# Start-up reordering: input DMA order, phase-angle work shared with the Pool engine, batched expert scales, and a new prologue order on the Vector and Scalar engines

A Trainium2 kernel in raw Bass, reviewed for correctness before it was run.

## The reference

~~~python
import numpy as np
import jax
import jax.numpy as jnp
def _softmax(x, axis=-1):
    return jax.nn.softmax(x, axis=axis)
def _gelu(x):
    return jax.nn.gelu(x, approximate=True)
def _silu(x):
    return jax.nn.silu(x)
def _sigmoid(x):
    return jax.nn.sigmoid(x)
def _layernorm(x, axis=-1, eps=1e-05):
    m = jnp.mean(x, axis=axis, keepdims=True)
    v = jnp.var(x, axis=axis, keepdims=True)
    return (x - m) / jnp.sqrt(v + eps)
def _scatter_add(tgt, idx, src, axis=0):
    return tgt.at[idx].add(src)
def _segment_sum(src, seg, n):
    return jax.ops.segment_sum(src, seg, n)
kernel_name = 'mk_early_fusion_embed_d1_tok_img4096_r4_97c338'
def setup_inputs(seed: int=0):
    np.random.seed(seed)
    _w = jnp.asarray
    def _rec_inputs():
        import jax
        import jax.numpy as jnp
        _rk = jax.random.key(seed)
        x = -0.0043416 + 0.998921 * jax.random.normal(jax.random.fold_in(_rk, 1), (64, 64, 64, 2), jnp.float32)
        x_txt = jax.random.randint(jax.random.fold_in(_rk, 51), (64, 32), 0, 32027, jnp.int32)
        return (x, x_txt)
    x, x_txt = _rec_inputs()
    def _L0_tok_setup():
        import jax, jax.numpy as jnp
        import numpy as np
        H, N, CH = (64, 64, 1)
        key = jax.random.key(seed)
        k1, k2, k3 = jax.random.split(key, 3)
        A_abslog = jnp.log(jax.random.uniform(k1, (H, N), dtype=jnp.float32, minval=0.5, maxval=0.999))
        A_phase = jax.random.uniform(k2, (H, N), dtype=jnp.float32, minval=-np.pi, maxval=np.pi)
        C = jax.random.normal(k3, (CH, H, N, 2), dtype=jnp.float32)
        return {'A_abslog': A_abslog, 'A_phase': A_phase, 'C': C, 'L': 1024}
    _L0_tok_all = _L0_tok_setup()
    _L0_tok_in = {k: v for k, v in _L0_tok_all.items() if k in ('A_abslog', 'A_phase')}
    del _L0_tok_all
    def _L0_txt_setup():
        import jax, jax.numpy as jnp
        import numpy as np
        ORIG_VOCAB = 8000
        NEW_VOCAB = 32
        EMBED_DIM = 1024
        BATCH, SEQ = (4, 1024)
        key = jax.random.key(seed)
        k1, k2, k3 = jax.random.split(key, 3)
        input_ids = jax.random.randint(k1, (BATCH, SEQ), 0, ORIG_VOCAB + NEW_VOCAB, dtype=jnp.int64 if jax.config.jax_enable_x64 else jnp.int32)
        orig_table = jax.random.normal(k2, (ORIG_VOCAB, EMBED_DIM), dtype=jnp.float32) * 0.02
        new_table = jax.random.normal(k3, (NEW_VOCAB, EMBED_DIM), dtype=jnp.float32) * 0.02
        return {'input_ids': input_ids, 'orig_table': orig_table, 'new_table': new_table}
    _L0_txt_all = _L0_txt_setup()
    _L0_txt_in = {k: v for k, v in _L0_txt_all.items() if k in ('orig_table', 'new_table')}
    del _L0_txt_all
    def _L0_attn_setup():
        import jax, jax.numpy as jnp
        import numpy as np
        HIDDEN = 1024
        NUM_HEADS = 32
        HEAD_DIM = HIDDEN // NUM_HEADS
        def _fp8_roundtrip(x):
            return x.astype(jnp.float8_e4m3fn).astype(jnp.float32)
        key = jax.random.key(seed)
        ks = jax.random.split(key, 10)
        B, S = (2, 1024)
        hidden_states = jax.random.normal(ks[0], (B, S, HIDDEN), dtype=jnp.float32)
        scale = 0.02
        def lin(kw, kb):
            w = jax.random.normal(kw, (HIDDEN, HIDDEN), dtype=jnp.float32) * scale
            b = jax.random.normal(kb, (HIDDEN,), dtype=jnp.float32) * scale
            return (w, b)
        wq, bq = lin(ks[1], ks[2])
        wk, bk = lin(ks[3], ks[4])
        wv, bv = lin(ks[5], ks[6])
        wl, bl = lin(ks[7], ks[8])
        wq, bq = (_fp8_roundtrip(wq), _fp8_roundtrip(bq))
        wk, bk = (_fp8_roundtrip(wk), _fp8_roundtrip(bk))
        wv, bv = (_fp8_roundtrip(wv), _fp8_roundtrip(bv))
        return {'hidden_states': hidden_states, 'wq': wq, 'bq': bq, 'wk': wk, 'bk': bk, 'wv': wv, 'bv': bv, 'wl': wl, 'bl': bl}
    _L0_attn_all = _L0_attn_setup()
    _L0_attn_in = {k: v for k, v in _L0_attn_all.items() if k in ('wq', 'bq', 'wk', 'bk', 'wv', 'bv', 'wl', 'bl')}
    del _L0_attn_all
    def _L0_ffn_setup():
        import jax, jax.numpy as jnp
        import numpy as np
        E = 8
        R = 8
        DIN = 1024
        DOUT = 1024
        TOP_K = 2
        SCALING = 2.0
        def _moe_lora(xf, gate_W, A, B):
            gate_probs = jax.nn.softmax(xf @ gate_W.T, axis=-1)
            weights, sel = jax.lax.top_k(gate_probs, TOP_K)
            weights = weights / jnp.sum(weights, axis=-1, keepdims=True)
            T = xf.shape[0]
            w_dense = jnp.zeros((T, E), xf.dtype).at[jnp.arange(T)[:, None], sel].add(weights)
            h = jnp.einsum('td,erd->ter', xf, A)
            h = h * (w_dense[:, :, None] * SCALING)
            return jnp.einsum('ter,eor->to', h, B)
        key = jax.random.key(seed)
        k0, k1, k2, k3, k4 = jax.random.split(key, 5)
        x = jax.random.normal(k0, (4, 512, DIN), jnp.float32)
        W_base = jax.random.normal(k1, (DOUT, DIN), jnp.float32) * 0.02
        gate_W = jax.random.normal(k2, (E, DIN), jnp.float32) * 0.02
        A = jax.random.normal(k3, (E, R, DIN), jnp.float32) * 0.02
        B = jax.random.normal(k4, (E, DOUT, R), jnp.float32) * 0.02
        return {'x': x, 'W_base': W_base, 'gate_W': gate_W, 'A': A, 'B': B}
    _L0_ffn_all = _L0_ffn_setup()
    _L0_ffn_in = {k: v for k, v in _L0_ffn_all.items() if k in ('W_base', 'gate_W', 'A', 'B')}
    del _L0_ffn_all
    return {'x': x, 'x_txt': x_txt, 'L0_tok_A_abslog': _L0_tok_in['A_abslog'], 'L0_tok_A_phase': _L0_tok_in['A_phase'], 'L0_txt_orig_table': _L0_txt_in['orig_table'], 'L0_txt_new_table': _L0_txt_in['new_table'], 'L0_attn_wq': _L0_attn_in['wq'], 'L0_attn_bq': _L0_attn_in['bq'], 'L0_attn_wk': _L0_attn_in['wk'], 'L0_attn_bk': _L0_attn_in['bk'], 'L0_attn_wv': _L0_attn_in['wv'], 'L0_attn_bv': _L0_attn_in['bv'], 'L0_attn_wl': _L0_attn_in['wl'], 'L0_attn_bl': _L0_attn_in['bl'], 'L0_ffn_W_base': _L0_ffn_in['W_base'], 'L0_ffn_gate_W': _L0_ffn_in['gate_W'], 'L0_ffn_A': _L0_ffn_in['A'], 'L0_ffn_B': _L0_ffn_in['B']}
def reference(x, x_txt, L0_tok_A_abslog, L0_tok_A_phase, L0_txt_orig_table, L0_txt_new_table, L0_attn_wq, L0_attn_bq, L0_attn_wk, L0_attn_bk, L0_attn_wv, L0_attn_bv, L0_attn_wl, L0_attn_bl, L0_ffn_W_base, L0_ffn_gate_W, L0_ffn_A, L0_ffn_B):
    import jax
    import jax.numpy as jnp
    def _L0_tok_ref(A_abslog, A_phase, C, L):
        import jax, jax.numpy as jnp
        import numpy as np
        H, N, CH = (64, 64, 1)
        A = jnp.exp(A_abslog + 1j * A_phase)
        dtA = jnp.log(A)
        Cc = C[..., 0] + 1j * C[..., 1]
        Cc = Cc * (A - 1.0) / dtA
        t = jnp.arange(L, dtype=jnp.float32)
        K = jnp.exp(dtA[:, :, None] * t)
        K = jnp.einsum('chn,hnl->chl', Cc, K)
        return 2.0 * K.real
    def _L0_txt_ref(input_ids, orig_table, new_table):
        import jax, jax.numpy as jnp
        import numpy as np
        ORIG_VOCAB = 8000
        NEW_VOCAB = 32
        EMBED_DIM = 1024
        BATCH, SEQ = (4, 1024)
        is_new = input_ids >= ORIG_VOCAB
        orig_idx = jnp.where(is_new, 0, input_ids)
        new_idx = jnp.where(is_new, input_ids - ORIG_VOCAB, 0)
        orig_emb = orig_table[orig_idx]
        new_emb = new_table[new_idx]
        return jnp.where(is_new[..., None], new_emb, orig_emb)
    def _L0_attn_ref(hidden_states, wq, bq, wk, bk, wv, bv, wl, bl):
        import jax, jax.numpy as jnp
        import numpy as np
        HIDDEN = 1024
        NUM_HEADS = 32
        HEAD_DIM = HIDDEN // NUM_HEADS
        def _fp8_roundtrip(x):
            return x.astype(jnp.float8_e4m3fn).astype(jnp.float32)
        B, S, E = hidden_states.shape
        H, D = (NUM_HEADS, HEAD_DIM)
        q = (hidden_states @ wq.T + bq).reshape(B, S, H, D)
        k = (hidden_states @ wk.T + bk).reshape(B, S, H, D)
        v = (hidden_states @ wv.T + bv).reshape(B, S, H, D)
        latent = hidden_states @ wl.T + bl
        scores = jnp.einsum('bshd,bstd->bsht', q, k) / np.sqrt(D).astype(np.float32)
        probs = jax.nn.softmax(scores, axis=-1)
        context = jnp.einsum('bsht,bstd->bshd', probs, v).reshape(B, S, E)
        return context
    def _L0_ffn_ref(x, W_base, gate_W, A, B):
        import jax, jax.numpy as jnp
        import numpy as np
        E = 8
        R = 8
        DIN = 1024
        DOUT = 1024
        TOP_K = 2
        SCALING = 2.0
        def _moe_lora(xf, gate_W, A, B):
            gate_probs = jax.nn.softmax(xf @ gate_W.T, axis=-1)
            weights, sel = jax.lax.top_k(gate_probs, TOP_K)
            weights = weights / jnp.sum(weights, axis=-1, keepdims=True)
            T = xf.shape[0]
            w_dense = jnp.zeros((T, E), xf.dtype).at[jnp.arange(T)[:, None], sel].add(weights)
            h = jnp.einsum('td,erd->ter', xf, A)
            h = h * (w_dense[:, :, None] * SCALING)
            return jnp.einsum('ter,eor->to', h, B)
        xf = x.reshape(-1, x.shape[-1])
        out = xf @ W_base.T + _moe_lora(xf, gate_W, A, B)
        return out.reshape(*x.shape[:-1], DOUT)
    h = _L0_tok_ref(L0_tok_A_abslog, L0_tok_A_phase, x, 1024)
    h = jnp.concatenate([h, _L0_txt_ref(x_txt, L0_txt_orig_table, L0_txt_new_table)], axis=1)
    h = h + _L0_attn_ref(_layernorm(h, axis=-1), L0_attn_wq, L0_attn_bq, L0_attn_wk, L0_attn_bk, L0_attn_wv, L0_attn_bv, L0_attn_wl, L0_attn_bl)
    h = h + _L0_ffn_ref(_layernorm(h, axis=-1), L0_ffn_W_base, L0_ffn_gate_W, L0_ffn_A, L0_ffn_B)
    return h
_drawn_inputs = setup_inputs
def setup_inputs(seed=0):
    import zlib
    import numpy as np
    out = dict(_drawn_inputs(seed))
    spreads = {}
    factors = {'L0_attn_bq': 8.0, 'L0_attn_bk': 8.0, 'L0_attn_bv': 2.837}
    for name, (base, spread) in spreads.items():
        noise = np.random.default_rng([zlib.crc32(name.encode()), seed]).standard_normal(out[name].shape)
        drawn = base * np.exp(spread * noise) if base else spread * noise
        out[name] = jnp.asarray(drawn.astype(out[name].dtype))
    for name, factor in factors.items():
        out[name] = (out[name] * factor).astype(out[name].dtype)
    return out
~~~

## The kernel before

This version passed the check below.

Parts that the change does not touch are left out, as marked.

~~~python
from contextlib import ExitStack
import concourse.bass as bass
from concourse import mybir
F32 = mybir.dt.float32
F16 = mybir.dt.float16
I32 = mybir.dt.int32
U32 = mybir.dt.uint32
ALU = mybir.AluOpType
ACT = mybir.ActivationFunctionType
AX = mybir.AxisListType
P = 128
D = 1024
KC = D // P
NHEAD = 32
HD = D // NHEAD
G = P // 32
TQ = P // G
HALF = 512
NE, RANK = 8, 8
NL = NE * RANK
NSSM = 64
NROW = 64
NCH = 64
NA, NB, NI = 16, 16, 4
NM = NA + NB + NI
TW = 2 * NA + 2 * NB + 2 * NI
NIT = 16
SHIFT = 2
NTILE = 3 * NIT
VOCAB_OLD, VOCAB = 8000, 8032
EPS = 1e-5
X_SCALE = 2.0 ** 10
W_TOP = 14
QKV_DOWN = 2.0 ** -21
P_SCALE = 2.0 ** 14
EXP_MASK = 0x7F800000
INV_2PI = 0.15915494309189535
TWO_PI = 6.283185307179586
PI_BELOW = 3.1415925
C1 = 6.28125
C2 = TWO_PI - C1
ROUND = 1.5 * 2.0 ** 23
ROUND10 = 1.5 * 2.0 ** 13
def build_kernel(nc, craw, phase, abslog, consts, ids, table, wq, wk, wv, wb, bias, gate_a, lora_b, out):
    with ExitStack() as ctx:
        def sb(name, shape, dt):
            return ctx.enter_context(nc.sbuf_tensor(name, shape, dt))
        def sem(name):
            return ctx.enter_context(nc.semaphore(name))
# ... lines 50 to 108 left out
        kvT = view(D)
        def stage(c, count=1):
            return area[:, (c + SHIFT) * D:(c + SHIFT + count) * D]
        ga_in, lb_in = diag_words[:, 0:KC * (NE + NL)], diag_words[:, 1024:2048]
        small = [diag_words[:, 2048 + 64 * i:2112 + 64 * i] for i in range(20)]
        ph_in, al_in, ph_w, ph_h, ph_l = small[0:5]
        sm = small[5:17]
        id_in = small[17][:, 0:16].bitcast(I32)
        idt = [small[17][:, 16 + 16 * i:32 + 16 * i] for i in range(2)]
        w_exp = [diag_words[:, 3328 + 256 * i:3584 + 256 * i] for i in range(2)]
        MH = NROW * NM
        assert NROW * TW == 2 * MH and 4 * MH <= (KC + 1) * D
        steps_at = (3 * KC + SHIFT) * D
        ang, cosv, turn, low = (area[:, steps_at + MH * i:steps_at + MH * (i + 1)] for i in range(4))
        tab = area[:, steps_at + 2 * MH:steps_at + 4 * MH].rearrange("p (h w) -> p h w", w=TW)
        expv = area[:, h1_at:h1_at + MH]
        gtmp = [kT2_words[:, 256 * i:256 * (i + 1)] for i in range(4)]
        tab_dram = nc.dram_tensor("power_tables", [P, NROW, TW], F32, kind="Internal").ap()
        pj = [ctx.enter_context(nc.psum_tensor(f"pj{i}", [P, HALF], F32)) for i in range(2)]
        ps_s = ctx.enter_context(nc.psum_tensor("ps_s", [P, D], F32))
        ps_c = ctx.enter_context(nc.psum_tensor("ps_c", [P, D], F32))
        ps_t = ctx.enter_context(nc.psum_tensor("ps_t", [P, D], F32))
        ps_g = ps_s[:, 0:NE + NL]
        ps_hs = ps_s[:, HALF:HALF + NL].bitcast(F16)
        names = """ids_in small_in const_in wq0_in wq1_in wk0_in wk1_in wv0_in wv1_in wb0_in wb1_in tab_out tab_in c_in gather row_out
        c_small c_idx c_ph c_low c_am c_ang c_abs c_exp c_tab c_g amax sumsq allmax allmax2 msq scale whi wlo neg diag0 idnow
        sv_done tokgen_ps h_tok stat1 rstd1 xn1 x1t_ps x1_hi x1_lo
        proj evac biased k_hi k_lo dq_hi dq_lo dv_hi dv_lo
        scores smax_d ssub sexp ssum_d srec_d pnorm pT_d p_hi p_lo
        ctx_ps ctxT resid stat2 rstd2 xn2 x2t_ps x2_hi x2_lo
        gate_ps lg gexp held_v held_p moe_d hs_d hst_ps hst_sb ffn fev pool_c""".split()
        S = {n: sem("s_" + n) for n in names}
        block = ctx.enter_context(nc.Block())
        def load_weight(eng, name, src):
            c, half = KC * "qkvb".index(name), KC // 2
            for k in range(2):
                eng.dma_start(stage(c + half * k, half), src[:, half * D * k:half * D * (k + 1)])\
                    .then_inc(S[f"w{name}{k}_in"], 16)
        @block.sync
        def _(sp):
            sp.dma_start(id_in, ids).then_inc(S["ids_in"], 16)
            sp.dma_start(const_sb[:, :], consts).then_inc(S["const_in"], 16)
            for dst, src in ((ph_in, phase), (al_in, abslog), (biasT[:, :, :], bias), (ga_in, gate_a), (lb_in, lora_b)):
                sp.dma_start(dst, src).then_inc(S["small_in"], 16)
            load_weight(sp, "k", wk)
            load_weight(sp, "v", wv)
            sp.wait_ge(S["c_tab"], 2)
            sp.dma_start(tab_dram, tab).then_inc(S["tab_out"], 16)
            sp.wait_ge(S["tab_out"], 16)
            def load_tok(q):
                sp.dma_start(tab_in.rearrange("p (h w) -> p h w", w=TW),
                             tab_dram[:, bass.ds(2 * q, 2), :]).then_inc(S["tab_in"], 16)
                sp.dma_start(c_in, craw[bass.ds(q, 1), :, :].rearrange("a p e -> p (a e)")).then_inc(S["c_in"], 16)
            load_tok(0)
            load_weight(sp, "b", wb)
            sp.wait_ge(S["sv_done"], 1)
            load_tok(1)
            def step(i, s, last):
                j = 3 * i + s
                if s != 1 and not last:
                    q = 2 * i + (2 if s == 0 else 3)
                    sp.wait_ge(S["sv_done"], q)
                    load_tok(q)
                if not (isinstance(j, int) and j == 0):
                    sp.wait_ge(S["fev"], 2 * j)
                    sp.dma_start(out[bass.ds(P * (j - 1), P), :], h_buf[(s + 2) % 3]).then_inc(S["row_out"], 16)
            for s in range(3):
                step(0, s, False)
# ... lines 177 to 179 left out
            for s in range(3):
                step(NIT - 1, s, True)
            sp.wait_ge(S["fev"], 2 * NTILE)
            sp.dma_start(out[P * (NTILE - 1):P * NTILE, :], h_buf[2]).then_inc(S["row_out"], 16)
            sp.wait_ge(S["row_out"], 16 * NTILE)
        @block.gpsimd
        def _(pool):
            g = nc.gpsimd
            g.memset(neg_half, -0.5)
            g.memset(plus_half, 0.5)
            g.memset(half_pi, 0.5 * 3.141592653589793).then_inc(S["neg"], 1)
            def root_max(name):
                n = "qkvb".index(name)
                pool.wait_ge(S["sumsq"], KC * (n + 1))
                g.partition_all_reduce(root[:, n, :], ssq[:, n, :], P, bass.bass_isa.ReduceOp.max)\
                    .then_inc(S["msq"], 1)
                pool.wait_ge(S["msq"], n + 1)
                g.tensor_tensor(out=root[:, n, :], in0=root[:, n, :], in1=plus_half.broadcast_to([P, KC]), op=ALU.pow)\
                    .then_inc(S["allmax"], 1)
            def gather(i):
                pool.sem_inc(S["held_p"], 1)
                g.tensor_copy(idx_now[:, :], idx_all[:, bass.ds(i, 1)]).then_inc(S["idnow"], 1)
                pool.wait_ge(S["idnow"], i + 1)
                pool.sem_inc(S["held_p"], 1)
                g.indirect_dma_start(h_buf[0], None, table,
                                     bass.IndirectOffsetOnAxis(ap=idx_now[:, :], axis=0),
                                     bounds_check=VOCAB - 1, oob_is_err=False).then_inc(S["gather"], 16)
            def sv_gen(q):
                cr, ci = (c_in[:, 2 * NCH * k:2 * NCH * (k + 1)].rearrange("p (h c) -> p h c", h=2)[:, :, None, :]
# ... lines 209 to 219 left out
                pv4 = prod.rearrange("p (h a b) -> p h a b", h=2, a=NA)
                pool.wait_ge(S["tab_in"], 16 * (q + 1))
                pool.wait_ge(S["c_in"], 16 * (q + 1))
                pool.wait_ge(S["tokgen_ps"], q)
                g.tensor_tensor(out=sm4, in0=cr, in1=p1, op=ALU.mult)
                g.tensor_tensor(out=pr4, in0=ci, in1=p2, op=ALU.mult).then_inc(S["pool_c"], 1)
                pool.wait_ge(S["pool_c"], 3 * q + 1)
                g.tensor_tensor(out=s_mat, in0=s_mat, in1=prod, op=ALU.add)
                g.tensor_tensor(out=vm4, in0=x1, in1=y1, op=ALU.mult).then_inc(S["pool_c"], 1)
                pool.wait_ge(S["pool_c"], 3 * q + 2)
                g.tensor_tensor(out=pv4, in0=x2, in1=y2, op=ALU.mult).then_inc(S["pool_c"], 1)
                pool.wait_ge(S["pool_c"], 3 * q + 3)
                g.tensor_tensor(out=v_mat, in0=v_mat, in1=prod, op=ALU.add).then_inc(S["sv_done"], 1)
            def rstd(n, stat_sem, mv, rs, done):
                pool.wait_ge(S[stat_sem], 2 * n + 2)
                pool.sem_inc(S["held_p"], 1)
                g.tensor_scalar(rs[:, 0:1], mv[:, 1:2], X_SCALE ** -2, EPS * X_SCALE ** -2, ALU.mult, ALU.add)\
                    .then_inc(S[done], 1)
                pool.wait_ge(S[done], 2 * n + 1)
                g.tensor_tensor(out=rs[:, 1:2], in0=rs[:, 0:1], in1=neg_half, op=ALU.pow).then_inc(S[done], 1)
            pool.wait_ge(S["neg"], 1)
            pool.wait_ge(S["c_idx"], 3)
            gather(0)
            def times_m(dst, src):
                return g.tensor_tensor(out=dst.rearrange("p (h m) -> p h m", m=NM),
                                       in0=src[:, :, None].broadcast_to([P, NROW, NM]),
                                       in1=m_list[:, None, :].broadcast_to([P, NROW, NM]), op=ALU.mult)
            pool.wait_ge(S["c_ph"], 1)
            times_m(low, ph_l).then_inc(S["c_low"], 1)
            pool.wait_ge(S["amax"], 1)
            g.partition_all_reduce(gmax[:, 4:10], amax[:, :], P, bass.bass_isa.ReduceOp.max).then_inc(S["allmax2"], 1)
            rstd(0, "stat1", mv1, rs1, "rstd1")
            root_max("q")
            times_m(expv, al_in).then_inc(S["c_am"], 1)
            pool.wait_ge(S["c_exp"], 1)
            cos3, exp3 = (x.rearrange("p (h m) -> p h m", m=NM) for x in (cosv, expv))
            g.tensor_tensor(out=tab[:, :, 0:NA], in0=cos3[:, :, 0:NA], in1=exp3[:, :, 0:NA], op=ALU.mult)\
                .then_inc(S["c_tab"], 1)
            root_max("k")
            pool.wait_ge(S["c_g"], 1)
            g.memset(diag_words, 0.0).then_inc(S["diag0"], 1)
            sv_gen(0)
            root_max("v")
            rstd(1, "stat1", mv1, rs1, "rstd1")
            sv_gen(1)
            root_max("b")
            def step(i, s, last):
                j = 3 * i + s
                pool.wait_ge(S["srec_d"], j + 1)
                p3 = prob.rearrange("p (t g) -> p t g", g=32)
                g.tensor_tensor(out=p3, in0=p3, in1=srec[:, :, None].broadcast_to([P, 32, 32]), op=ALU.mult)\
                    .then_inc(S["pnorm"], 1)
                if s == 1 and not last:
                    pool.wait_ge(S["row_out"], 16 * j)
                    pool.wait_ge(S["gather"], 16 * i + 16)
                    gather(i + 1)
                if s == 0 and not last:
# ... lines 277 to 282 left out
            for s in range(3):
                step(0, s, False)
            with pool.Fori(1, NIT - 1) as i:
                for s in range(3):
                    step(i, s, False)
# ... lines 288 to 290 left out
        def _(dve):
            v = nc.vector
            n_small = [0]
            def chained(ins, name):
                n_small[0] += 1
                ins.then_inc(S[name], 1)
                dve.wait_ge(S[name], n_small[0])
            dve.wait_ge(S["ids_in"], 16)
            v.tensor_scalar(idt[0], id_in, 0.0, float(VOCAB_OLD), ALU.is_lt, ALU.mult).then_inc(S["c_idx"], 1)
            dve.wait_ge(S["c_idx"], 1)
            v.tensor_tensor(idt[1], id_in, idt[0], ALU.add).then_inc(S["c_idx"], 1)
            dve.wait_ge(S["c_idx"], 2)
            v.tensor_scalar(idx_all[:, :], idt[1], 0.0, float(VOCAB - 1), ALU.max, ALU.min).then_inc(S["c_idx"], 1)
            dve.wait_ge(S["const_in"], 16)
            v.tensor_copy(ident16[:, :], ident)
            dve.wait_ge(S["small_in"], 16 * 5)
            def link(ins):
                chained(ins, "c_small")
            link(v.tensor_scalar(sm[0], ph_in, INV_2PI, ROUND, ALU.mult, ALU.add))
            link(v.tensor_scalar(sm[0], sm[0], -ROUND, None, ALU.add))
            link(v.scalar_tensor_tensor(ph_w, sm[0], -C1, ph_in, ALU.mult, ALU.add))
            link(v.scalar_tensor_tensor(ph_w, sm[0], -C2, ph_w, ALU.mult, ALU.add))
            link(v.tensor_scalar(ph_h, ph_w, ROUND10, None, ALU.add))
            link(v.tensor_scalar(ph_h, ph_h, -ROUND10, None, ALU.add))
            v.tensor_tensor(ph_l, ph_w, ph_h, ALU.subtract).then_inc(S["c_ph"], 1)
            dve.wait_ge(S["c_ph"], 1)
            def hm(x):
                return x.rearrange("p (h m) -> p h m", m=NM)
            def per_h(x):
                return x[:, :, None].broadcast_to([P, NROW, NM])
            def angles_a():
                m_b = m_list[:, None, :].broadcast_to([P, NROW, NM])
                link(v.tensor_tensor(hm(ang), per_h(ph_h), m_b, ALU.mult))
                link(v.tensor_tensor(hm(cosv), per_h(ph_w), m_b, ALU.mult))
                link(v.tensor_scalar(turn, cosv, INV_2PI, ROUND, ALU.mult, ALU.add))
                link(v.tensor_scalar(turn, turn, -ROUND, None, ALU.add))
                link(v.scalar_tensor_tensor(ang, turn, -C1, ang, ALU.mult, ALU.add))
            def angles_b():
                dve.wait_ge(S["c_low"], 1)
                link(v.tensor_tensor(ang, ang, low, ALU.add))
                link(v.scalar_tensor_tensor(ang, turn, -C2, ang, ALU.mult, ALU.add))
                v.tensor_scalar(ang, ang, PI_BELOW, -PI_BELOW, ALU.min, ALU.max).then_inc(S["c_ang"], 1)
            def tables():
                dve.wait_ge(S["c_exp"], 1)
                cos3, sin3, exp3 = hm(cosv), hm(ang), hm(expv)
                lo_p, hi_p = slice(0, NSSM), slice(NSSM, P)
                xa, yb, ic, one = slice(0, NA), slice(NA, NA + NB), slice(NA + NB, NM), NA + 1
                link(v.tensor_tensor(sm[1], cos3[:, :, one], exp3[:, :, one], ALU.mult))
                link(v.tensor_scalar(sm[1], sm[1], -1.0, None, ALU.add))
                link(v.tensor_tensor(sm[2], sin3[:, :, one], exp3[:, :, one], ALU.mult))
                link(v.tensor_tensor(sm[3], al_in, al_in, ALU.mult))
                link(v.tensor_tensor(sm[4], ph_w, ph_w, ALU.mult))
                link(v.tensor_tensor(sm[3], sm[3], sm[4], ALU.add))
                link(v.reciprocal(sm[5], sm[3]))
# ... lines 345 to 365 left out
                v.tensor_tensor(tab[lo_p, :, o:o + NB], cos3[lo_p, :, yb], exp3[lo_p, :, yb], ALU.mult)
                v.tensor_tensor(tab[hi_p, :, o:o + NB], sin3[hi_p, :, yb], exp3[hi_p, :, yb], ALU.mult)
                v.tensor_tensor(tab[lo_p, :, o + NB:o + 2 * NB], sin3[lo_p, :, yb], exp3[lo_p, :, yb], ALU.mult)
                v.tensor_tensor(tab[hi_p, :, o + NB:o + 2 * NB], cos3[hi_p, :, yb], exp3[hi_p, :, yb], ALU.mult)
                o = 2 * NA + 2 * NB
                p_c, q_c = slice(o, o + NI), slice(o + NI, o + 2 * NI)
                v.tensor_tensor(tab[lo_p, :, p_c], g4[0][lo_p], g4[1][lo_p], ALU.subtract)
                v.scalar_tensor_tensor(tab[hi_p, :, p_c], g4[2][hi_p], -1.0, g4[3][hi_p], ALU.mult, ALU.subtract)
                v.scalar_tensor_tensor(tab[lo_p, :, q_c], g4[2][lo_p], -1.0, g4[3][lo_p], ALU.mult, ALU.subtract)
                v.tensor_tensor(tab[hi_p, :, q_c], g4[1][hi_p], g4[0][hi_p], ALU.subtract).then_inc(S["c_tab"], 1)
                dve.wait_ge(S["c_tab"], 2)
                dve.sem_inc(S["c_g"], 1)
            def scale_of(k):
                pb, ub, db = (x[:, k:k + 1].bitcast(I32) for x in (pow2, up, down))
                link(v.tensor_scalar(pow2[:, k:k + 1], pow2[:, k:k + 1], 2.0 ** -40, None, ALU.max))
                link(v.tensor_scalar(pb, pb, EXP_MASK, None, ALU.bitwise_and))
                link(v.tensor_scalar(ub, pb, -1.0, float((2 * 127 + W_TOP) << 23), ALU.mult, ALU.add))
                link(v.tensor_scalar(db, pb, float(-(W_TOP << 23)), None, ALU.add))
            def norm_stats(n, slot, mv, w, sem_name):
                for k in range(2):
                    ins = v.bn_stats(stat[:, w, 6 * k:6 * k + 6], h_buf[slot][:, HALF * k:HALF * (k + 1)])
                ins.then_inc(S[sem_name], 1)
                dve.wait_ge(S[sem_name], 2 * n + 1)
                dve.sem_inc(S["held_v"], 1)
                v.bn_aggr(mv[:, :], stat[:, w, :]).then_inc(S[sem_name], 1)
            def norm_apply(n, slot, mv, rs, rsem, done):
                dve.wait_ge(S[rsem], 2 * n + 2)
                v.tensor_scalar(xn, h_buf[slot], mv[:, 0:1], rs[:, 1:2], ALU.subtract, ALU.mult).then_inc(S[done], 1)
            def split_lo(n, xT, hi_sem, lo_sem):
                dve.wait_ge(S[hi_sem], n + 1)
                v.tensor_tensor(xT[:, 1, :, :].rearrange("p k t -> p (k t)"), ps_t[:, :],
                                xT[:, 0, :, :].rearrange("p k t -> p (k t)"), ALU.subtract).then_inc(S[lo_sem], 1)
            def evac(n, u):
                dst = (qT, kvT, kvT)[u // 2].rearrange("p (t b) -> p b t", b=32)[:, 16 * (u % 2):16 * (u % 2) + 16, :]
                dve.wait_ge(S["proj"], 6 * n + u + 1)
                v.transpose(dst, pj[u % 2][:, :].rearrange("p (b t) -> p b t", t=32)).then_inc(S["evac"], 1)
            def add_bias(n, w):
                t3 = (qT, kvT, kvT)[w].rearrange("p (t b) -> p t b", b=32)
                dve.wait_ge(S["evac"], 6 * n + 2 * w + 2)
                v.scalar_tensor_tensor(t3, t3, QKV_DOWN, biasT[:, w, :][:, None, :].broadcast_to([P, 32, 32]),
                                       ALU.mult, ALU.add).then_inc(S["biased"], 1)
            def diag_lo(src, hi_sem, lo_sem, n, quadrants=range(G)):
                for r in quadrants:
                    q = slice(32 * r, 32 * r + 32)
                    dve.wait_ge(S[hi_sem], G * n + r + 1)
                    ins = v.tensor_tensor(diag[q, 1, :, q], src[q, :].rearrange("p (t b) -> p t b", b=32),
                                          diag[q, 0, :, q], ALU.subtract)
                if r == G - 1:
                    ins.then_inc(S[lo_sem], 1)
            def first_norm(n, slot, kind, q):
                if kind == "tok":
                    dve.wait_ge(S["h_tok"], q + 1)
                else:
                    dve.wait_ge(S["gather"], 16 * (q + 1))
                norm_stats(n, slot, mv1, 0, "stat1")
            ga3 = ga_in.rearrange("p (k n) -> p k n", k=KC)
            def magnitudes():
                for k in range(3):
                    v.tensor_reduce(amax[:, k:k + 1], biasT[:, k, :], AX.X, ALU.max, apply_absolute_value=True)
                v.tensor_reduce(amax[:, 3:4], ga3[:, :, 0:NE], AX.XY, ALU.max, apply_absolute_value=True)
                v.tensor_reduce(amax[:, 4:5], ga3[:, :, NE:], AX.XY, ALU.max, apply_absolute_value=True)
                v.tensor_reduce(amax[:, 5:6], lb_in, AX.X, ALU.max, apply_absolute_value=True).then_inc(S["amax"], 1)
            def expert_weights():
                dve.wait_ge(S["allmax2"], 1)
                for k, col in ((4, 7), (5, 8), (6, 9)):
                    link(v.tensor_copy(pow2[:, k:k + 1], gmax[:, col:col + 1]))
                    scale_of(k)
                lb_hi, lb_lo = lb_split[:, 0, :], lb_split[:, 1, :]
                for lo_c, hi_c, k in ((0, NE, 4), (NE, NE + NL, 5)):
                    link(v.tensor_scalar(ga_split[:, 0, :, lo_c:hi_c], ga3[:, :, lo_c:hi_c], up[:, k:k + 1], None, ALU.mult))
                    link(v.scalar_tensor_tensor(ga_split[:, 1, :, lo_c:hi_c], ga3[:, :, lo_c:hi_c], up[:, k:k + 1],
                                                ga_split[:, 0, :, lo_c:hi_c], ALU.mult, ALU.subtract))
                link(v.tensor_scalar(lb_hi, lb_in, up[:, 6:7], None, ALU.mult))
                link(v.scalar_tensor_tensor(lb_lo, lb_in, up[:, 6:7], lb_hi, ALU.mult, ALU.subtract))
            def scale_weight(name):
                n = "qkvb".index(name)
                dve.wait_ge(S["allmax"], n + 1)
                dve.wait_ge(S["allmax2"], 1)
                link(v.tensor_reduce(gmax[:, n:n + 1], root[:, n, :], AX.X, ALU.max))
                if n < 3:
                    link(v.scalar_tensor_tensor(pow2[:, n:n + 1], gmax[:, 4 + n:5 + n], 1.0 / 32, gmax[:, n:n + 1],
                                                ALU.mult, ALU.max))
                else:
                    link(v.tensor_tensor(fac[:, 7:8], pow2[:, 5:6], pow2[:, 6:7], ALU.mult))
                    link(v.scalar_tensor_tensor(pow2[:, n:n + 1], fac[:, 7:8], 128.0, gmax[:, n:n + 1],
                                                ALU.mult, ALU.max))
                scale_of(n)
                if n < 3:
                    ins = v.tensor_scalar(biasT[:, n, :], biasT[:, n, :], up[:, n:n + 1], X_SCALE * QKV_DOWN,
                                          ALU.mult, ALU.mult)
                else:
                    ins = v.tensor_scalar(fac[:, 5:6], down[:, 3:4], 1 / X_SCALE, None, ALU.mult)
                ins.then_inc(S["scale"], 1)
            def weight_lo(name):
                n = "qkvb".index(name)
                for k in range(KC):
                    dve.wait_ge(S["whi"], KC * n + k + 1)
                    v.scalar_tensor_tensor(wsplit[name][:, k, 1, :], stage(KC * n + k), up[:, n:n + 1],
                                           wsplit[name][:, k, 0, :], ALU.mult, ALU.subtract).then_inc(S["wlo"], 1)
            magnitudes()
            angles_a()
            first_norm(0, 0, "text", 0)
            angles_b()
            norm_apply(0, 0, mv1, rs1, "rstd1", "xn1")
            scale_weight("q")
            split_lo(0, x1T, "x1_hi", "x1_lo")
            weight_lo("q")
            expert_weights()
            tables()
            scale_weight("k")
            evac(0, 0)
            weight_lo("k")
            evac(0, 1)
            dve.wait_ge(S["scale"], 1)
            add_bias(0, 0)
            scale_weight("v")
            evac(0, 2)
            evac(0, 3)
            dve.wait_ge(S["scale"], 2)
            add_bias(0, 1)
            dve.wait_ge(S["k_hi"], 1)
            v.tensor_tensor(kT2[:, 1, :], kvT, kT2[:, 0, :], ALU.subtract).then_inc(S["k_lo"], 1)
            weight_lo("v")
            first_norm(1, 1, "tok", 0)
            dve.wait_ge(S["diag0"], 1)
            diag_lo(qT, "dq_hi", "dq_lo", 0)
            dve.wait_ge(S["k_lo"], 1)
            evac(0, 4)
            evac(0, 5)
            dve.wait_ge(S["scale"], 3)
            add_bias(0, 2)
            dve.wait_ge(S["x1t_ps"], 1)
            norm_apply(1, 1, mv1, rs1, "rstd1", "xn1")
            split_lo(1, x1T, "x1_hi", "x1_lo")
            scale_weight("b")
# ... lines 501 to 508 left out
            def ffn_evac(n, slot):
                for k in range(2):
                    hs = h_buf[slot][:, HALF * k:HALF * (k + 1)]
                    dve.wait_ge(S["ffn"], 2 * n + k + 1)
                    v.scalar_tensor_tensor(hs, pj[k][:, :], fac[:, 5:6], hs, ALU.mult, ALU.add).then_inc(S["fev"], 1)
            def step(i, s, last):
                j = 3 * i + s
# ... lines 516 to 522 left out
                dve.wait_ge(S["scores"], j + 1)
                v.tensor_reduce(smax[:, :], sc3, AX.X, ALU.max).then_inc(S["smax_d"], 1)
                dve.wait_ge(S["smax_d"], j + 1)
                v.tensor_tensor(p3, sc3, smax[:, :, None].broadcast_to([P, 32, 32]), ALU.subtract).then_inc(S["ssub"], 1)
                dve.wait_ge(S["sexp"], j + 1)
                v.tensor_reduce(ssum[:, :], p3, AX.X, ALU.add).then_inc(S["ssum_d"], 1)
                dve.wait_ge(S["ssum_d"], 2 * j + 1)
                v.reciprocal(ssum[:, :], ssum[:, :]).then_inc(S["ssum_d"], 1)
# ... lines 531 to 538 left out
                dve.wait_ge(S["p_hi"], j + 1)
                v.tensor_tensor(pT2[:, 1, :], pT, pT2[:, 0, :], ALU.subtract).then_inc(S["p_lo"], 1)
                if more:
                    evac(j + 1, 1)
# ... lines 543 to 552 left out
                dve.wait_ge(S["ctxT"], j + 1)
                v.scalar_tensor_tensor(h_buf[s], pT, fac[:, 4:5], h_buf[s], ALU.mult, ALU.add).then_inc(S["resid"], 1)
                dve.wait_ge(S["resid"], j + 1)
                norm_stats(j, s, mv2, 1, "stat2")
                if more:
                    dve.wait_ge(S["k_hi"], j + 2)
                    v.tensor_tensor(kT2[:, 1, :], kvT, kT2[:, 0, :], ALU.subtract).then_inc(S["k_lo"], 1)
                if make or more:
                    dve.wait_ge(S["x1t_ps"], j + 2)
# ... lines 562 to 586 left out
                mchain(v.tensor_scalar(lg, ps_g[:, 0:NE], fac[:, 6:7], None, ALU.mult))
                v.tensor_reduce(nmx, lg, AX.X, ALU.max, negate=True).then_inc(S["lg"], 1)
                dve.wait_ge(S["gexp"], j + 1)
                mchain(v.reciprocal(rs_, sm1))
# ... lines 591 to 606 left out
                assert cnt[0] == 14
                v.tensor_tensor(hs2[:, 1, :], hsf[:, :], hs2[:, 0, :], ALU.subtract).then_inc(S["hs_d"], 1)
            for s in range(3):
                step(0, s, False)
# ... lines 611 to 617 left out
        def _(act):
            a = nc.scalar
            def sum_squares(name):
                n = "qkvb".index(name)
                for k in range(KC):
                    if k % (KC // 2) == 0:
                        act.wait_ge(S[f"w{name}{k // (KC // 2)}_in"], 16)
                    if KC * n + k > 0:
                        act.wait_ge(S["sumsq"], KC * n + k)
                    a.activation(ps_c[:, :], stage(KC * n + k), ACT.Square,
                                 accum_out=ssq[:, n, k:k + 1]).then_inc(S["sumsq"], 1)
            def weight_hi(name):
                n = "qkvb".index(name)
                act.wait_ge(S["scale"], n + 1)
                for k in range(KC):
                    if KC * n + k >= SHIFT:
                        act.wait_ge(S["wlo"], KC * n + k - SHIFT + 1)
                    a.activation(wsplit[name][:, k, 0, :], stage(KC * n + k), ACT.Copy, scale=up[:, n:n + 1])\
                        .then_inc(S["whi"], 1)
            def h_evac(q, slot, j):
                act.wait_ge(S["tokgen_ps"], q + 1)
                if not (isinstance(j, int) and j == 0):
                    act.wait_ge(S["row_out"], 16 * j)
                a.activation(h_buf[slot], ps_t[:, :], ACT.Copy).then_inc(S["h_tok"], 1)
            def hi_of(n, xT, ready, done, before=None):
                act.wait_ge(S[ready], n + 1)
                if before is not None:
                    act.wait_ge(S["proj"], before)
                a.activation(xT[:, 0, :, :].rearrange("p k t -> p (k t)"), ps_t[:, :], ACT.Copy).then_inc(S[done], 1)
            def diag_hi(src, done):
                for r in range(G):
                    q = slice(32 * r, 32 * r + 32)
                    a.activation(diag[q, 0, :, q], src[q, :].rearrange("p (t b) -> p t b", b=32), ACT.Copy)\
                        .then_inc(S[done], 1)
            load_weight(act, "q", wq)
            sum_squares("q")
            hi_of(0, x1T, "x1t_ps", "x1_hi")
            weight_hi("q")
            act.wait_ge(S["neg"], 1)
            act.wait_ge(S["c_ang"], 1)
            a.activation(cosv, ang, ACT.Abs).then_inc(S["c_abs"], 1)
            act.wait_ge(S["c_abs"], 1)
            a.activation(cosv, cosv, ACT.Sin, scale=-1.0, bias=half_pi)
            a.activation(ang, ang, ACT.Sin)
            act.wait_ge(S["c_am"], 1)
            a.activation(expv, expv, ACT.Exp).then_inc(S["c_exp"], 1)
            sum_squares("k")
            weight_hi("k")
            sum_squares("v")
            act.wait_ge(S["biased"], 2)
            a.activation(kT2[:, 0, :], kvT, ACT.Copy).then_inc(S["k_hi"], 1)
            weight_hi("v")
            act.wait_ge(S["diag0"], 1)
            diag_hi(qT, "dq_hi")
            h_evac(0, 1, 0)
            sum_squares("b")
            hi_of(1, x1T, "x1t_ps", "x1_hi", 6)
            weight_hi("b")
            def step(i, s, last):
                j = 3 * i + s
                more = not (last and s == 2)
                make = s == 0 or not last
                act.wait_ge(S["ssub"], j + 1)
                a.activation(prob, prob, ACT.Exp, scale=fac[:, 3:4]).then_inc(S["sexp"], 1)
                act.wait_ge(S["scores"], j + 1)
                act.wait_ge(S["biased"], 3 * j + 3)
                diag_hi(kvT, "dv_hi")
                if make and s != 1:
                    h_evac(2 * i + 1 + s // 2, (s + 2) % 3, j)
                act.wait_ge(S["pT_d"], j + 1)
                a.activation(pT2[:, 0, :], pT, ACT.Copy).then_inc(S["p_hi"], 1)
                if more:
                    act.wait_ge(S["biased"], 3 * j + 5)
                    a.activation(kT2[:, 0, :], kvT, ACT.Copy).then_inc(S["k_hi"], 1)
                hi_of(j, x2T, "x2t_ps", "x2_hi")
                if more:
                    act.wait_ge(S["ctx_ps"], j + 1)
                    act.wait_ge(S["biased"], 3 * j + 4)
                    diag_hi(qT, "dq_hi")
                if make:
                    hi_of(j + 2, x1T, "x1t_ps", "x1_hi", 6 * j + 12)
                act.wait_ge(S["lg"], j + 1)
                a.activation(moe[:, 8:16], moe[:, 0:8], ACT.Exp, bias=moe[:, 48:49], accum_out=moe[:, 49:50])\
                    .then_inc(S["gexp"], 1)
                act.wait_ge(S["hst_ps"], j + 1)
                a.activation(hsT[:, :], ps_hs, ACT.Copy).then_inc(S["hst_sb"], 1)
            for s in range(3):
# ... lines 705 to 711 left out
        def _(pe):
            t = nc.tensor
            PASSES = ((0, 0), (0, 1), (1, 0))
# ... lines 715 to 722 left out
            def transposes(n, ready, done):
# ... lines 724 to 726 left out
                ins.then_inc(S[done], 1)
            def unit(dst, xT, w, half, stop, chunks=range(KC)):
                for k in chunks:
                    for a, (x, y) in enumerate(PASSES):
# ... lines 731 to 734 left out
            def project(n, u, before=None, chunks=range(KC)):
# ... lines 736 to 745 left out
                if chunks[-1] == KC - 1:
                    ins.then_inc(S["proj"], 1)
            pe.wait_ge(S["const_in"], 16)
            transposes(0, "xn1", "x1t_ps")
            for u in range(6):
                if u == 4:
                    tokgen(0)
                for k in range(KC):
                    pe.wait_ge(S["wlo"], KC * (u // 2) + k + 1)
                    project(0, u, chunks=range(k, k + 1))
            pe.wait_ge(S["h_tok"], 1)
            transposes(1, "xn1", "x1t_ps")
            def step(i, s, last):
# ... lines 759 to 809 left out
                if first:
                    pe.wait_ge(S["wlo"], 4 * KC)
                unit(pj[0][:, :], x2T, wsplit["b"], 0, False)
                if more:
# ... lines 814 to 817 left out
                pe.wait_ge(S["hs_d"], j + 1)
                t.transpose(ps_hs, hs2[:, :, :].rearrange("p s e -> p (s e)"), ident16[:, :]).then_inc(S["hst_ps"], 1)
                unit(pj[1][:, :], x2T, wsplit["b"], 1, False, range(KC - 1, KC))
                pe.wait_ge(S["hst_sb"], j + 1)
# ... lines 822 to 833 left out
def kernel(**inputs):
# ... lines 835 to 869 left out
    aps = [nc.dram_tensor(k, v.shape, mb.dt.from_np(v.dtype), kind="ExternalInput").ap() for k, v in arrays.items()]
    out = nc.dram_tensor("out_rows", (NTILE * P, D), mb.dt.float32, kind="ExternalOutput").ap()
# ... lines 872 to 877 left out
~~~

## The change

The change shortens the prologue before the main loop. The phase input gets its own semaphore and arrives early, `wq` is loaded from the sync queue, and one of the two large angle products moves from the Vector engine to Pool. The three expert scales are computed in one batch with fewer waits. The Vector and Scalar engines take up the query weights and the first projection sooner, and the power tables later.

~~~diff
--- before.py
+++ after.py
@@ -129,10 +129,10 @@
         ps_c = ctx.enter_context(nc.psum_tensor("ps_c", [P, D], F32))
         ps_t = ctx.enter_context(nc.psum_tensor("ps_t", [P, D], F32))
         ps_g = ps_s[:, 0:NE + NL]
         ps_hs = ps_s[:, HALF:HALF + NL].bitcast(F16)
-        names = """ids_in small_in const_in wq0_in wq1_in wk0_in wk1_in wv0_in wv1_in wb0_in wb1_in tab_out tab_in c_in gather row_out
-        c_small c_idx c_ph c_low c_am c_ang c_abs c_exp c_tab c_g amax sumsq allmax allmax2 msq scale whi wlo neg diag0 idnow
+        names = """ids_in ph_in small_in const_in wq0_in wq1_in wk0_in wk1_in wv0_in wv1_in wb0_in wb1_in tab_out tab_in c_in gather row_out
+        c_small c_idx c_ph c_phm c_low c_am c_ang c_abs c_exp c_tab c_g amax sumsq allmax allmax2 msq scale whi wlo neg diag0 idnow
         sv_done tokgen_ps h_tok stat1 rstd1 xn1 x1t_ps x1_hi x1_lo
         proj evac biased k_hi k_lo dq_hi dq_lo dv_hi dv_lo
         scores smax_d ssub sexp ssum_d srec_d pnorm pT_d p_hi p_lo
         ctx_ps ctxT resid stat2 rstd2 xn2 x2t_ps x2_hi x2_lo
@@ -146,10 +146,12 @@
                     .then_inc(S[f"w{name}{k}_in"], 16)
         @block.sync
         def _(sp):
             sp.dma_start(id_in, ids).then_inc(S["ids_in"], 16)
+            sp.dma_start(ph_in, phase).then_inc(S["ph_in"], 16)
             sp.dma_start(const_sb[:, :], consts).then_inc(S["const_in"], 16)
-            for dst, src in ((ph_in, phase), (al_in, abslog), (biasT[:, :, :], bias), (ga_in, gate_a), (lb_in, lora_b)):
+            load_weight(sp, "q", wq)
+            for dst, src in ((al_in, abslog), (biasT[:, :, :], bias), (ga_in, gate_a), (lb_in, lora_b)):
                 sp.dma_start(dst, src).then_inc(S["small_in"], 16)
             load_weight(sp, "k", wk)
             load_weight(sp, "v", wv)
             sp.wait_ge(S["c_tab"], 2)
@@ -244,13 +246,16 @@
                 return g.tensor_tensor(out=dst.rearrange("p (h m) -> p h m", m=NM),
                                        in0=src[:, :, None].broadcast_to([P, NROW, NM]),
                                        in1=m_list[:, None, :].broadcast_to([P, NROW, NM]), op=ALU.mult)
             pool.wait_ge(S["c_ph"], 1)
+            pool.wait_ge(S["const_in"], 16)
+            times_m(cosv, ph_w).then_inc(S["c_phm"], 1)
             times_m(low, ph_l).then_inc(S["c_low"], 1)
+            rstd(0, "stat1", mv1, rs1, "rstd1")
             pool.wait_ge(S["amax"], 1)
             g.partition_all_reduce(gmax[:, 4:10], amax[:, :], P, bass.bass_isa.ReduceOp.max).then_inc(S["allmax2"], 1)
-            rstd(0, "stat1", mv1, rs1, "rstd1")
             root_max("q")
+            pool.wait_ge(S["small_in"], 16 * 4)
             times_m(expv, al_in).then_inc(S["c_am"], 1)
             pool.wait_ge(S["c_exp"], 1)
             cos3, exp3 = (x.rearrange("p (h m) -> p h m", m=NM) for x in (cosv, expv))
             g.tensor_tensor(out=tab[:, :, 0:NA], in0=cos3[:, :, 0:NA], in1=exp3[:, :, 0:NA], op=ALU.mult)\
@@ -300,11 +305,9 @@
             dve.wait_ge(S["c_idx"], 1)
             v.tensor_tensor(idt[1], id_in, idt[0], ALU.add).then_inc(S["c_idx"], 1)
             dve.wait_ge(S["c_idx"], 2)
             v.tensor_scalar(idx_all[:, :], idt[1], 0.0, float(VOCAB - 1), ALU.max, ALU.min).then_inc(S["c_idx"], 1)
-            dve.wait_ge(S["const_in"], 16)
-            v.tensor_copy(ident16[:, :], ident)
-            dve.wait_ge(S["small_in"], 16 * 5)
+            dve.wait_ge(S["ph_in"], 16)
             def link(ins):
                 chained(ins, "c_small")
             link(v.tensor_scalar(sm[0], ph_in, INV_2PI, ROUND, ALU.mult, ALU.add))
             link(v.tensor_scalar(sm[0], sm[0], -ROUND, None, ALU.add))
@@ -320,9 +323,9 @@
                 return x[:, :, None].broadcast_to([P, NROW, NM])
             def angles_a():
                 m_b = m_list[:, None, :].broadcast_to([P, NROW, NM])
                 link(v.tensor_tensor(hm(ang), per_h(ph_h), m_b, ALU.mult))
-                link(v.tensor_tensor(hm(cosv), per_h(ph_w), m_b, ALU.mult))
+                dve.wait_ge(S["c_phm"], 1)
                 link(v.tensor_scalar(turn, cosv, INV_2PI, ROUND, ALU.mult, ALU.add))
                 link(v.tensor_scalar(turn, turn, -ROUND, None, ALU.add))
                 link(v.scalar_tensor_tensor(ang, turn, -C1, ang, ALU.mult, ALU.add))
             def angles_b():
@@ -374,13 +377,14 @@
                 v.scalar_tensor_tensor(tab[lo_p, :, q_c], g4[2][lo_p], -1.0, g4[3][lo_p], ALU.mult, ALU.subtract)
                 v.tensor_tensor(tab[hi_p, :, q_c], g4[1][hi_p], g4[0][hi_p], ALU.subtract).then_inc(S["c_tab"], 1)
                 dve.wait_ge(S["c_tab"], 2)
                 dve.sem_inc(S["c_g"], 1)
-            def scale_of(k):
-                pb, ub, db = (x[:, k:k + 1].bitcast(I32) for x in (pow2, up, down))
-                link(v.tensor_scalar(pow2[:, k:k + 1], pow2[:, k:k + 1], 2.0 ** -40, None, ALU.max))
+            def scale_of(k, count=1):
+                cols = slice(k, k + count)
+                pb, ub, db = (x[:, cols].bitcast(I32) for x in (pow2, up, down))
+                link(v.tensor_scalar(pow2[:, cols], pow2[:, cols], 2.0 ** -40, None, ALU.max))
                 link(v.tensor_scalar(pb, pb, EXP_MASK, None, ALU.bitwise_and))
-                link(v.tensor_scalar(ub, pb, -1.0, float((2 * 127 + W_TOP) << 23), ALU.mult, ALU.add))
+                v.tensor_scalar(ub, pb, -1.0, float((2 * 127 + W_TOP) << 23), ALU.mult, ALU.add)
                 link(v.tensor_scalar(db, pb, float(-(W_TOP << 23)), None, ALU.add))
             def norm_stats(n, slot, mv, w, sem_name):
                 for k in range(2):
                     ins = v.bn_stats(stat[:, w, 6 * k:6 * k + 6], h_buf[slot][:, HALF * k:HALF * (k + 1)])
@@ -426,17 +430,18 @@
                 v.tensor_reduce(amax[:, 4:5], ga3[:, :, NE:], AX.XY, ALU.max, apply_absolute_value=True)
                 v.tensor_reduce(amax[:, 5:6], lb_in, AX.X, ALU.max, apply_absolute_value=True).then_inc(S["amax"], 1)
             def expert_weights():
                 dve.wait_ge(S["allmax2"], 1)
-                for k, col in ((4, 7), (5, 8), (6, 9)):
-                    link(v.tensor_copy(pow2[:, k:k + 1], gmax[:, col:col + 1]))
-                    scale_of(k)
+                link(v.tensor_copy(pow2[:, 4:7], gmax[:, 7:10]))
+                scale_of(4, 3)
                 lb_hi, lb_lo = lb_split[:, 0, :], lb_split[:, 1, :]
-                for lo_c, hi_c, k in ((0, NE, 4), (NE, NE + NL, 5)):
-                    link(v.tensor_scalar(ga_split[:, 0, :, lo_c:hi_c], ga3[:, :, lo_c:hi_c], up[:, k:k + 1], None, ALU.mult))
-                    link(v.scalar_tensor_tensor(ga_split[:, 1, :, lo_c:hi_c], ga3[:, :, lo_c:hi_c], up[:, k:k + 1],
-                                                ga_split[:, 0, :, lo_c:hi_c], ALU.mult, ALU.subtract))
+                cols = ((slice(0, NE), 4), (slice(NE, NE + NL), 5))
+                for c, k in cols:
+                    v.tensor_scalar(ga_split[:, 0, :, c], ga3[:, :, c], up[:, k:k + 1], None, ALU.mult)
                 link(v.tensor_scalar(lb_hi, lb_in, up[:, 6:7], None, ALU.mult))
+                for c, k in cols:
+                    v.scalar_tensor_tensor(ga_split[:, 1, :, c], ga3[:, :, c], up[:, k:k + 1], ga_split[:, 0, :, c],
+                                           ALU.mult, ALU.subtract)
                 link(v.scalar_tensor_tensor(lb_lo, lb_in, up[:, 6:7], lb_hi, ALU.mult, ALU.subtract))
             def scale_weight(name):
                 n = "qkvb".index(name)
                 dve.wait_ge(S["allmax"], n + 1)
@@ -461,24 +466,26 @@
                 for k in range(KC):
                     dve.wait_ge(S["whi"], KC * n + k + 1)
                     v.scalar_tensor_tensor(wsplit[name][:, k, 1, :], stage(KC * n + k), up[:, n:n + 1],
                                            wsplit[name][:, k, 0, :], ALU.mult, ALU.subtract).then_inc(S["wlo"], 1)
+            angles_a()
+            v.tensor_copy(ident16[:, :], ident)
+            first_norm(0, 0, "text", 0)
+            dve.wait_ge(S["small_in"], 16 * 4)
             magnitudes()
-            angles_a()
-            first_norm(0, 0, "text", 0)
-            angles_b()
             norm_apply(0, 0, mv1, rs1, "rstd1", "xn1")
             scale_weight("q")
+            weight_lo("q")
             split_lo(0, x1T, "x1_hi", "x1_lo")
-            weight_lo("q")
+            angles_b()
             expert_weights()
-            tables()
-            scale_weight("k")
             evac(0, 0)
-            weight_lo("k")
             evac(0, 1)
             dve.wait_ge(S["scale"], 1)
             add_bias(0, 0)
+            scale_weight("k")
+            tables()
+            weight_lo("k")
             scale_weight("v")
             evac(0, 2)
             evac(0, 3)
             dve.wait_ge(S["scale"], 2)
@@ -648,21 +655,20 @@
                 for r in range(G):
                     q = slice(32 * r, 32 * r + 32)
                     a.activation(diag[q, 0, :, q], src[q, :].rearrange("p (t b) -> p t b", b=32), ACT.Copy)\
                         .then_inc(S[done], 1)
-            load_weight(act, "q", wq)
             sum_squares("q")
+            weight_hi("q")
             hi_of(0, x1T, "x1t_ps", "x1_hi")
-            weight_hi("q")
+            sum_squares("k")
             act.wait_ge(S["neg"], 1)
             act.wait_ge(S["c_ang"], 1)
             a.activation(cosv, ang, ACT.Abs).then_inc(S["c_abs"], 1)
             act.wait_ge(S["c_abs"], 1)
             a.activation(cosv, cosv, ACT.Sin, scale=-1.0, bias=half_pi)
             a.activation(ang, ang, ACT.Sin)
             act.wait_ge(S["c_am"], 1)
             a.activation(expv, expv, ACT.Exp).then_inc(S["c_exp"], 1)
-            sum_squares("k")
             weight_hi("k")
             sum_squares("v")
             act.wait_ge(S["biased"], 2)
             a.activation(kT2[:, 0, :], kvT, ACT.Copy).then_inc(S["k_hi"], 1)
~~~

## The check

The check is the build for the chip, then a run in the instruction-level simulator with its race detector on. The run must end, and the outputs must be finite and agree with the reference within bounds. The ways it can end:

A. it passes
B. a data race: two accesses to the same memory (SBUF, PSUM or DRAM) that nothing orders, a PSUM bank conflict among them
C. a semaphore race: a wait that different increments can meet, or an increment or clear that is not ordered with a wait and can change what the wait sees
D. deadlock or hang: instructions wait on each other for ever, whether the build finds the cycle, the simulator stops, or the run times out
E. NaN or inf turns up in an output or on the way
F. wrong values: finite, but they differ from the reference by more than the check allows
G. a read of memory that was never written or still holds another tile's data, or an access out of bounds
H. the build refuses the kernel: no space, an operand or instruction that the hardware rules do not allow, or a check of the builder such as low-precision accumulation
I. the chip stops the program with an error

## The review, before the run

**Constants (least trusted place).** Both `ident` and `m_list` appear to be slices of `const_sb`. Their definitions are in omitted lines. However, no visible instruction writes `m_list`, the other small inputs are phase, abslog, bias, gate and lora, and the change adds `pool.wait_ge(S["const_in"], 16)` just before Pool's first use of `m_list`.

The old Vector stream ran `dve.wait_ge(S["const_in"], 16)` before everything that used the constants. The new stream replaces that with `dve.wait_ge(S["ph_in"], 16)`.

The Vector waits up to the first large product are `ids_in` 16, `c_idx` 1 and 2, `ph_in` 16, `c_small` 1 to 6 and `c_ph` 1. None comes from the constants DMA or from anything that waited on it. Next is `angles_a`, whose first instruction is `link(v.tensor_tensor(hm(ang), per_h(ph_h), m_b, ALU.mult))`, and `m_b` is `m_list`.

The wait that would carry `const_in` across through Pool, `dve.wait_ge(S["c_phm"], 1)`, stands one line later. It covers `turn` and the `ident16` copy, but not this read.

The phase DMA is issued ahead of the constants DMA, so its completion proves nothing about the constants. The Trainium skill's "DMA: Bandwidth & Descriptors" says only the full completion semaphore shows that data has landed, and one queue does not order two DMAs.

In time, the constants probably land during the seven small phase instructions, so values may well be right. The write of `const_sb` and the Vector read are still unordered.

**Other cross-engine buffers.**
- `cosv`: Pool writes it and increments `c_phm`; Vector waits before reading. ACT overwrites it only after `c_ang`. Safe.
- `ph_w`, `ph_l`: written before the `c_ph` increment that Pool waits on. Safe.
- `low` and `turn` against `tab`: `angles_b` finishes before `c_ang`, then `c_exp`, then any table write. Safe.
- `al_in`, `biasT`, `ga_in`, `lb_in`: four DMAs give 64, and Vector and Pool both wait for 64. Safe.
- `diag_words` clear: behind `c_g`, after `tables()`, which follows `expert_weights()`. Safe.
- `qT` is now written before `tables()` reads `expv`. `expv` is 2304 words from `h1_at`, and the placement of the views is hidden. This is a smaller doubt.
- `gtmp` in `kT2_words`: `kT2` is first written after `biased` 2, which follows `tables()`. Safe.

**Same-engine chains.** `ub` in `scale_of` no longer has its own wait. The linked `db` instruction follows it on the in-order engine, and `ub` is read only after that. The ga high parts are covered by the link on `lb_hi`. Columns 4:7 from `gmax` 7:10 match the three former copies.

**Deadlock trace.** Pool issues both angle products, then `rstd(0)` waits `stat1` 2. Vector reaches that before `magnitudes()`, needing only `c_phm` and the gather. ACT's `weight_hi("q")` and Vector's `weight_lo("q")` alternate before both turn to `x1T`. ACT runs `hi_of(0)`, then Vector runs `split_lo` and `angles_b`. `sum_squares("k")` brings `sumsq` to 16, then `c_exp` lets Pool reach `root_max("k")`. That raises `allmax` to 2 for `scale_weight("k")`. `evac(0, 0)` and `evac(0, 1)` need only the query weights and x1. No cycle.

**Counts and PSUM.** `scale` still rises in the order q, k, v, b, and `wlo` and `whi` keep their order. `sum_squares` writes `ps_c`, while `hi_of` and `split_lo` use `ps_t` and are ordered by `x1_hi`. `wq0_in` and `wq1_in` each keep one producer, now on the sync queue.

**Numerics.** The arithmetic is unchanged, apart from the cosine-angle product running on Pool.

Chances: A 8%, B 82%, C 1%, D 2%, E 1%, F 3%, G 2%, H 1%, I 0%.

Forecast: B.

## The result

The version failed with a data race.

~~~text
RaceCondition: Single-core race (core 0)
READ(const_sb) without proper synchronization with prior op WRITE(const_sb) that updates s_const_in to 16, but this READ only waited on s_const_in >= 0. The prior op is SDMA packets on HWDGE queue of SP (qSPDynamicHW) engines 0,1,2,3,4,5,6,7,8,9,10,11,12,13,14,15 (#2 on engine 0).
Prior Instruction I-54 :  SP DMACopy out=[dt.float32@const_sb_set:[[172, 128], [1, 172]]] in=[dt.float32@in_consts_set:[[172, 128], [1, 172]]] queue=qSPDynamicHW mode=Copy oob_is_err=True cce_op=AluOpType.bypass single_packet=False ant_dge_precooked=True  update:S[s_const_in]+=16
Current Instruction I-523 : DVE TensorTensor wait:S[s_c_ph]>=1 out=[dt.float32@area_set+26624:[[50064, 128], [1, 2304]]] in=[dt.float32@area_set+39104:[[50064, 128], [1, 64], [0, 36]], dt.float32@const_sb_set:[[172, 128], [0, 64], [1, 36]]] op=AluOpType.mult  update:S[s_c_small]++1
~~~

## The repair

A later version passed the same check. Against the failing version:

~~~diff
--- before.py
+++ after.py
@@ -461,18 +461,19 @@
                 else:
                     ins = v.tensor_scalar(fac[:, 5:6], down[:, 3:4], 1 / X_SCALE, None, ALU.mult)
                 ins.then_inc(S["scale"], 1)
             def weight_lo(name):
                 n = "qkvb".index(name)
                 for k in range(KC):
                     dve.wait_ge(S["whi"], KC * n + k + 1)
                     v.scalar_tensor_tensor(wsplit[name][:, k, 1, :], stage(KC * n + k), up[:, n:n + 1],
                                            wsplit[name][:, k, 0, :], ALU.mult, ALU.subtract).then_inc(S["wlo"], 1)
+            dve.wait_ge(S["const_in"], 16)
             angles_a()
             v.tensor_copy(ident16[:, :], ident)
             first_norm(0, 0, "text", 0)
             dve.wait_ge(S["small_in"], 16 * 4)
             magnitudes()
             norm_apply(0, 0, mv1, rs1, "rstd1", "xn1")
             scale_weight("q")
             weight_lo("q")
             split_lo(0, x1T, "x1_hi", "x1_lo")
~~~

## Why

**The lines.** The old Vector stream held these two lines before any phase arithmetic:

`dve.wait_ge(S["const_in"], 16)`
`v.tensor_copy(ident16[:, :], ident)`

The wait stood beside the identity copy, but it also covered every later Vector read of `const_sb`, including `m_list` in `angles_a`. The change deleted it, put `dve.wait_ge(S["ph_in"], 16)` in its place, and moved the copy below `angles_a()`. The first instruction of `angles_a` still reads `m_list`:

`link(v.tensor_tensor(hm(ang), per_h(ph_h), m_b, ALU.mult))`

**The message identifies that line.** With `NM` = 16 + 16 + 4 = 36 and `NROW` = 64, one product has 64 × 36 = 2304 words, which is the printed output length. The output starts at `area_set+26624`. `steps_at` is (3 × 8 + 2) × 1024 = 26624, which is where `ang` starts. The second input is `const_sb_set:[[172, 128], [0, 64], [1, 36]]`: 36 constants repeated over 64 rows, the shape of `m_b`. So `m_list` lies in `const_sb`. The instruction carries `wait:S[s_c_ph]>=1`, which comes from the `dve.wait_ge(S["c_ph"], 1)` shortly before `angles_a`.

**Why nothing orders it.** Up to that instruction Vector has waited for `ids_in` 16, `c_idx` 1 and 2, `ph_in` 16, `c_small` 1 to 6 and `c_ph` 1. The two DMA semaphores belong to other transfers, and the rest are Vector's own increments. None follows from the constants DMA, hence "this READ only waited on s_const_in >= 0".

Pool does wait for `const_in` 16 before `times_m(cosv, ph_w)`, and Vector waits for the resulting `c_phm`. That wait is the line after the faulty read, so it cannot protect it.

**The repair.** It is one added line, `dve.wait_ge(S["const_in"], 16)`, directly before `angles_a()`. Every Vector use of `m_list` and `ident` comes after it in Vector's stream. The count of 16 is the whole increment of the constants DMA, which has one `then_inc`. This is a cure: it supplies the missing edge from the write to the read. The other lines in the repair's diff are context. Every other part of the reordering is kept, so none of it stopped the later version from passing this check. The phase reduction still runs before the constants are needed, so the early start for `ph_in` survives.

**Not settled.** The tool message names one race. It does not show whether the `ident16` copy, which in the failing version had only the indirect order through `c_phm`, would have been accepted. No output values of the failing version are shown, so whether the constants had landed in that run is unknown.

## On a chip

The fault is real on a chip: if the constants arrive after the phase data and the short phase arithmetic, Vector multiplies by old bytes and the angles, and so the power tables, are wrong with no error raised. The Trainium skill's "DMA: Bandwidth & Descriptors" says that only a transfer's full completion count shows that its data has landed, and that sharing an engine or queue does not order a later transfer behind an earlier one's writes. How often the constants would be late is not shown; the seven Vector instructions in between may often hide it.

## The review in hindsight

The review named the exact instruction and the right letter. The deciding step was to list every wait Vector passes before `angles_a` and ask of each whether it could follow from the constants DMA: "None comes from the constants DMA or from anything that waited on it." It then noticed that `dve.wait_ge(S["c_phm"], 1)`, which could have carried the order across from Pool, stands one line too late.

The definition of `m_list` was left out, so its place in `const_sb` was an inference from the added Pool wait and the absence of any visible writer. The message confirms it.

The smaller doubt it kept open, `qT` written before `tables()` reads `expv`, did not bear out. The repaired version keeps that order and passes.

## What to carry to other kernels

When a wait is deleted or moved together with the instruction beside it, list every later read on that engine of the buffer the wait covered, and find the wait that now protects each one. A wait that another engine makes on the same DMA gives this engine nothing until it waits, directly or through a third engine, on an increment that comes after that wait; check which side of that line each read is on. When one input is split off onto its own semaphore, the remaining inputs keep their own needs: arrival of one DMA is no proof that another issued after it has landed.
